# A change to a kernel

A Trainium2 kernel in raw Bass. Each change is traced through the code before it is run; then its result is given, and at the end why.

## The inputs

The reference program's inputs, by name, type and shape:

~~~text
x: float32 [8, 256, 128]
ctx_1024: float32 [8, 64, 128]
L0_attn_W_Q: float32 [16, 64, 128]
L0_attn_W_K: float32 [16, 64, 128]
L0_attn_W_V: float32 [16, 64, 128]
L0_attn_W_O: float32 [16, 128, 64]
L0_xattn_Wq: float32 [128, 128]
L0_xattn_bq: float32 [128]
L0_xattn_Wk: float32 [128, 128]
L0_xattn_bk: float32 [128]
L0_xattn_Wv: float32 [128, 128]
L0_xattn_bv: float32 [128]
L0_xattn_Wo: float32 [128, 128]
L0_xattn_bo: float32 [128]
L0_ffn_router_w: float32 [128, 14]
L0_ffn_rms_w: float32 [14, 128]
L0_ffn_w1: float32 [14, 128, 256]
L0_ffn_w2: float32 [14, 256, 128]
L0_ffn_rms_w_s: float32 [2, 128]
L0_ffn_w1_s: float32 [2, 128, 256]
L0_ffn_w2_s: float32 [2, 256, 128]
L1_attn_W_q: float32 [512, 128]
L1_attn_W_k: float32 [512, 128]
L1_attn_W_v: float32 [128, 128]
L1_attn_W_alpha_w: float32 [512, 128]
L1_attn_W_alpha_b: float32 [512]
L1_attn_W_o: float32 [128, 128]
L1_xattn_Wq: float32 [128, 128]
L1_ffn_router_w: float32 [64, 128]
L1_ffn_e_bias: float32 [64]
L1_ffn_Wg: float32 [64, 128, 64]
L1_ffn_Wu: float32 [64, 128, 64]
L1_ffn_Wd: float32 [64, 64, 128]
L1_ffn_SWg: float32 [128, 128]
L1_ffn_SWu: float32 [128, 128]
L1_ffn_SWd: float32 [128, 128]
~~~

## The kernel

This version passes the check below. Parts that the changes do not touch are left out, as marked.

~~~python
import math
from contextlib import ExitStack
import numpy as np
import concourse.bass as bass
from concourse import mybir
from concourse.alu_op_type import AluOpType as ALU
ACT = mybir.ActivationFunctionType
AX = mybir.AxisListType
F32 = mybir.dt.float32
F32R = mybir.dt.float32r
ds = bass.ds
B, S, D = 8, 256, 128
N = B * S
T = N // 128
SC = 64
CH = 512
NC_ = N // CH
H0, DH = 16, 64
PAIRS = H0 // 2
HX, DX = 16, 8
# ... lines 21 to 23 left out
LN_EPS, RMS_EPS, EPS = 1e-5, 1.1920929e-07, 1e-8
BIG = 1e30
def decoder_program(nc, a, out):
    CTX_PE = {"ck_ready": 1, "cv_ready": 2, "kn_ready": 3, "gt_ready": 4, "g2_ready": 5, "ke_ready": 6, "ve_ready": 7, "kk_ready": 8}
    CTX_ACT = {"ck_exp": 1, "cv_done": 2, "wq_hi": 3, "g2_done": 11, "ke_done": 12, "ve_done": 13, "kk_done": 14}
    CTX_DVE = {"ck_pos": 1, "ck_done": 2, "kn_sum": 3, "gbt_done": 4, "wq_lo": 5, "wr_split": 7}
# ... lines 30 to 32 left out
    def sem(name):
        if name not in sems:
            sems[name] = ctx.enter_context(nc.semaphore(name))
        return sems[name]
    def sb(name, shape, dt=F32, scope=ctx):
        return scope.enter_context(nc.sbuf_tensor(name, shape, dt))
    with ctx:
        PS = ctx.enter_context(nc.psum_tensor("PS", [128, 8 * CH], F32))
        def bank(n, w=CH, k=1):
            return PS[:, n * CH:n * CH + (k - 1) * CH + w]
        Xp = sb("Xp", [128, (B + 1) * S])
        X = Xp[:, S:].rearrange("p (t d) -> p t d", d=D)
        XTh = sb("XTh", [128, N], F32R)
        XTl = sb("XTl", [128, N], F32R)
        ident = sb("ident", [128, 128])
        blockones = sb("blockones", [128, 128])
        sel2 = sb("sel2", [128, 72], F32R)
        cmask = sb("cmask", [128, 2 * 128])
        ones = sb("ones", [128, 128])
        scratch = sb("scratch", [128, 16])
# ... lines 53 to 58 stand in the diff
        ctxT = sb("ctxT", [128, B * SC])
        halfones = sb("halfones", [128, 2])
        wx = sb("wx", [128, 4, 128])
        bq = sb("bq", [128, 1])
        brow = sb("brow", [1, 3 * 128])
        G2 = sb("G2", [128, B, 128])
        wqh = sb("wqh", [128, 128], F32R)
        wql = sb("wql", [128, 128], F32R)
# ... lines 67 to 118 left out
        EQ = sb("EQ", [128, N], F32, sbs)
        RQ = sb("RQ", [128, N], F32, sbs)
        Q = sb("Q", [128, N], F32, sbs)
        SQ = sb("SQ", [128, N], F32, sbs)
        sbs.close()
        sc = ExitStack()
        XS = sb("XS", [128, T, 128], F32, sc)
# ... lines 126 to 222 left out
        def scores(par, q):
            r, h = q // 2, q % 2
            c = (2 * par + r) * CH + h * (128 if r == 0 else 256)
# ... lines 226 to 266 stand in the diff
            sp.dma_start(wx[:, :, :], a["wx"]).then_inc(sem("ctx_in"), 16)
            sp.dma_start(brow[:, :], a["brow"]).then_inc(sem("ctx_in"), 16)
            sp.dma_start(bq[:, :], a["bq"]).then_inc(sem("ctx_in"), 16)
# ... lines 270 to 272 left out
            sp.dma_start(X, a["x"]).then_inc(sem("x_in"), 16)
            sp.dma_start(wr_in[:, :], a["wr0"]).then_inc(sem("wr_in"), 16)
            for name, dst in (("wd", wd_in), ("abias", abias), ("wo1", wo1), ("wqe", wqe), ("wr1", wr1_in),
                              ("ebias", ebias), ("wsh", wsh)):
                sp.dma_start(dst[tuple([slice(None)] * len(dst.shape))], a[name]).then_inc(sem("l1_in"), 16)
            sp.wait_ge(sem("x_added"), NC_)
# ... lines 279 to 283 left out
            sp.wait_ge(sem("x_added"), 2 * NC_ + NC_)
# ... lines 285 to 289 left out
                sp.wait_ge(sem("ln_x"), 5 * T + 4 * c + 4)
# ... lines 291 to 293 left out
        def _(pool):
# ... lines 295 to 317 left out
            pool.wait_ge(sem("ctx_dve"), CTX_DVE["ck_done"])
            pool.tensor_tensor(csq[:, :, :], ck[:, :, :], ck[:, :, :], ALU.mult).then_inc(sem("ctx_pool"), 1)
            pool.wait_ge(sem("ctx_dve"), CTX_DVE["kn_sum"])
            pool.tensor_tensor(kn[:, :], kn[:, :], neghalf[:, 0:B], ALU.pow).then_inc(sem("ctx_pool"), 1)
            def divide(g, k):
                slot, par = (k - 1) % 4, (k - 1) % 2
                pool.wait_ge(sem("rl_done"), g + 1)
                for r, w in ((0, 128), (1, 256)):
                    v = P[:, slot, 256 * r:256 * r + 2 * w].rearrange("p (h c) -> p h c", h=2)
                    f = rl[:, par, 2 * r:2 * r + 2].rearrange("p (h o) -> p h o", o=1).to_broadcast([128, 2, w])
                    last = pool.tensor_tensor(v, v, f, ALU.mult)
                last.then_inc(sem("norm_done"), 1)
            with pool.Fori(0, B // 2) as i:
# ... lines 331 to 354 stand in the diff
            pool.memset(Hf[:, 3, :], 0.0).then_inc(sem("h_done"), 2)
# ... lines 356 to 365 left out
            with pool.Fori(0, E0 // 2) as i:
                for s in range(2):
                    e = i * 2 + s
                    pool.wait_ge(sem(f"w_in{s}"), i * 16 + 16)
                    pool.tensor_tensor(W0[s][:, 0:HID], W0[s][:, 0:HID], rw[:, ds(e, 1)].to_broadcast([128, HID]),
                                       ALU.mult).then_inc(sem("w_scaled"), 1)
                    pool.wait_ge(sem("w_scaled"), e + 1)
                    pool.wait_ge(sem("down_done"), i * 16 + 11 + 8 * s)
                    pool.tensor_tensor(W0h[s][:, :], W0[s][:, :], ones[:, 0:1].to_broadcast([128, 2 * HID]),
                                       ALU.mult).then_inc(sem("w_rounded"), 1)
# ... lines 376 to 382 stand in the diff
                pool.tensor_tensor(ZR[:, t, :], ZR[:, t, :], ZA[:, t, :], ALU.add).then_inc(sem("z_sp"), 1)
# ... lines 384 to 394 left out
            def floor_terms(g, par):
                pool.wait_ge(sem("sgn_done"), g + 1)
                pool.wait_ge(sem("abs_done"), g + 1)
                pool.tensor_tensor(dfb[par][:, :], dfb[par][:, :], sgb[:, :], ALU.mult).then_inc(sem("signed_done"), 1)
# ... lines 399 to 401 left out
                pool.tensor_tensor(later(gb[par]), later(dfb[par]), later(r0b[par]), ALU.add).then_inc(sem("floor_done"), 1)
# ... lines 403 to 413 stand in the diff
            pool.memset(FH[:, 3, :], 0.0).then_inc(sem("fh_done"), 1)
# ... lines 415 to 422 left out
            with pool.Fori(0, E1 // 4) as i:
                for s in range(2):
# ... lines 425 to 427 left out
                    pool.tensor_tensor(W3h[s][:, :], W3[s][:, :], ones[:, 0:1].to_broadcast([128, 384]), ALU.mult).then_inc(sem("f_rounded"), 1)
                    pool.tensor_copy(fsel[s][:, :, :], sel2[:, ds(j * 2, 2)].rearrange("p (e o) -> p e o", o=1)
# ... lines 430 to 436 stand in the diff
            act.activation(ce[:, :, :], bank(0).rearrange("p (a d) -> p a d", a=4), ACT.Exp).then_inc(sem("ctx_act"), 1)
            act.wait_ge(sem("ctx_pe"), CTX_PE["cv_ready"])
            act.activation(cv[:, :, :], bank(1).rearrange("p (a d) -> p a d", a=4), ACT.Copy).then_inc(sem("ctx_act"), 1)
            act.activation(wqh[:, :], wx[:, 3, :], ACT.Copy).then_inc(sem("ctx_act"), 1)
            act.wait_ge(sem("ctx_pool"), CTX_POOL["kn_done"])
            act.wait_ge(sem("ctx_pe"), CTX_PE["g2_ready"])
            for b in range(B):
                src = bank(5 + b % 2)[:, b // 2 * 128:b // 2 * 128 + 128]
                act.activation(G2[:, b, :], src, ACT.Copy, scale=kn[:, b:b + 1]).then_inc(sem("ctx_act"), 1)
            act.wait_ge(sem("ctx_pe"), CTX_PE["ke_ready"])
            act.activation(kTe[:, :], bank(0), ACT.Copy).then_inc(sem("ctx_act"), 1)
# ... lines 448 to 451 left out
            for n in range(8):
                act.wait_ge(sem("fold"), n + 1)
                dst = (NVh if n < 4 else Mh)[:, n % 4 * CH:n % 4 * CH + CH]
# ... lines 455 to 461 left out
            def exps(g, k):
                par, slot = (k - 1) % 2, (k - 1) % 4
                for q in range(4):
                    c, w = piece(q)
                    act.wait_ge(sem("masked"), g * 4 + q + 1)
                    last = act.activation(P[:, slot, c:c + w], P[:, slot, c:c + w], ACT.Exp, scale=-1.0,
                                          bias=mn[:, par, q:q + 1], accum_out=ls[:, par, q:q + 1])
                last.then_inc(sem("exp_done"), 1)
            with act.Fori(0, B // 2) as i:
                for k in range(STEPS):
                    g = i * STEPS + k
                    act.wait_ge(sem("u_ready"), g + 1)
                    act.activation(Uh[:, :], UB, ACT.Copy).then_inc(sem("u_hi"), 1)
# ... lines 475 to 477 left out
                    act.activation(VO[:, t, 4 * q4:4 * q4 + 4, :], UB, ACT.Copy).then_inc(sem("vo_done"), 1)
# ... lines 479 to 500 stand in the diff
            act.wait_ge(sem("lg_sub"), 1)
            act.activation(Lg[:, :, :], Lg[:, :, :], ACT.Exp).then_inc(sem("lg_exp"), 1)
            for c in range(NC_):
                act.wait_ge(sem("gates_T"), c + 1)
                act.activation(SELT[:, c * CH:c * CH + CH], bank(4 + c), ACT.Copy).then_inc(sem("gates_out"), 1)
            def round_h(U, k):
                act.wait_ge(sem("h_done"), U + 2)
                act.activation(HH[:, (k - 1) % 4, :], Hf[:, (k - 1) % 4, :], ACT.Copy).then_inc(sem("hh_done"), 1)
            with act.Fori(0, E0 // 2) as i:
# ... lines 510 to 515 left out
            round_h(E0 * 8, 0)
# ... lines 517 to 523 stand in the diff
                    if t >= 2:
                        act.wait_ge(sem("pr_done"), t - 1)
                    act.activation(QS[:, t % 2, :], bank(4 + t % 2), ACT.Copy).then_inc(sem("qs_done"), 1)
# ... lines 527 to 529 left out
                    act.activation(ZA[:, t, :], ZA[:, t, :], ACT.Exp, scale=-1.0).then_inc(sem("z_exp"), 1)
                for t in range(first, end):
                    act.wait_ge(sem("z_exp"), t + 1)
                    act.activation(ZA[:, t, :], ZA[:, t, :], ACT.Ln, bias=1.0).then_inc(sem("z_ln"), 1)
            act.wait_ge(sem("ea_arg"), 1)
            act.activation(ea[:, :], ea[:, :], ACT.Exp).then_inc(sem("e_ab"), 1)
            act.activation(eb[:, :], eb[:, :], ACT.Exp).then_inc(sem("e_ab"), 1)
            def head_selector(b, slot):
                src = (sel2[:, ds(b, 64)] if not isinstance(b, int) else sel2[:, b:b + 64]).bitcast(F32)
# ... lines 539 to 542 left out
            with act.Fori(0, B // 2) as i:
                for k in range(2):
                    g = i * 2 + k
                    act.wait_ge(sem("scan2_done"), g + 1)
                    for r in range(4):
                        act.wait_ge(sem("w_bc"), g * 4 + r + 1)
                        act.activation(Wb[k][:, r * CH:r * CH + CH], bank(r % 2), ACT.Copy).then_inc(sem("w_copied"), 1)
# ... lines 550 to 552 left out
                    act.wait_ge(sem("scan1_done"), g + 2)
# ... lines 554 to 568 stand in the diff
            act.wait_ge(sem("logits_T"), 1 + 1)
            act.activation(SCo[:, :, :], bank(4, CH, 2).rearrange("p (t e) -> p t e", e=E1), ACT.Exp, scale=-1.0).then_inc(sem("f_exp"), 1)
            for c in range(NC_):
# ... lines 572 to 576 left out
                act.activation(FHH[:, c % 2, :], FH[:, c % 2, :], ACT.Copy).then_inc(sem("sh_hh"), 1)
            for c in range(NC_):
                act.wait_ge(sem("gates_T"), NC_ + c + 1)
                act.activation(SELT1[:, c * CH:c * CH + CH], bank(4 + c), ACT.Copy).then_inc(sem("gates_out"), 1)
            def round_f(U, k):
                act.wait_ge(sem("fh_done"), U + 1)
                act.activation(FHH[:, (k - 1) % 4, :], FH[:, (k - 1) % 4, :], ACT.Copy).then_inc(sem("fhh_done"), 1)
            act.wait_ge(sem("sh_down"), NC_)
            with act.Fori(0, E1 // 4) as i:
# ... lines 586 to 591 left out
            round_f(E1 * 2, 0)
# ... lines 593 to 598 stand in the diff
            dve.memset(sel2[:, 64:72].bitcast(F32), 0.0)
            dve.tensor_tensor(sel2[:, 0:64], ident[:, 0:64], ident[:, 64:128], ALU.add).then_inc(sem("sel2_done"), 1)
            dve.tensor_reduce(halfones[:, :], ident[:, :].rearrange("p (a c) -> p a c", a=2), AX.X, ALU.add).then_inc(sem("halves"), 1)
            dve.wait_ge(sem("ctx_act"), CTX_ACT["ck_exp"])
            dve.tensor_scalar(ck[:, :, :], bank(0).rearrange("p (a d) -> p a d", a=4), 0.0, None, ALU.max).then_inc(sem("ctx_dve"), 1)
            dve.wait_ge(sem("ctx_pool"), CTX_POOL["ck_neg"])
            dve.wait_ge(sem("ctx_dve"), CTX_DVE["ck_pos"])
            dve.tensor_tensor(ck[:, :, :], ck[:, :, :], ce[:, :, :], ALU.add).then_inc(sem("ctx_dve"), 1)
            dve.wait_ge(sem("ctx_pe"), CTX_PE["kn_ready"])
            dve.tensor_scalar(kn[:, :], bank(2, B), float(S), None, ALU.mult).then_inc(sem("ctx_dve"), 1)
# ... lines 609 to 611 left out
                              ALU.mult).then_inc(sem("ctx_dve"), 1)
            dve.wait_ge(sem("ctx_act"), CTX_ACT["wq_hi"])
            dve.tensor_tensor(wql[:, :], wx[:, 3, :], wqh[:, :].bitcast(F32), ALU.subtract).then_inc(sem("ctx_dve"), 1)
            dve.wait_ge(sem("wr_in"), 16)
            dve.wait_ge(sem("wr_zero"), 2)
            dve.tensor_copy(wrh[:, 0:E0R], wr_in[:, :]).then_inc(sem("ctx_dve"), 1)
            dve.wait_ge(sem("ctx_dve"), CTX_DVE["wr_split"] - 1)
            dve.tensor_tensor(wrl[:, 0:E0R], wr_in[:, :], wrh[:, 0:E0R].bitcast(F32), ALU.subtract).then_inc(sem("ctx_dve"), 1)
# ... lines 620 to 654 left out
            def mask_and_max(g, k):
# ... lines 656 to 658 left out
                for q in range(4):
                    c, w = piece(q)
                    dve.tensor_tensor_reduce(out=P[:, slot, c:c + w], in0=scores(par, q), in1=cmask[:, 256 - w:256],
                                             scale=1.0, scalar=3e38, op0=ALU.add, op1=ALU.min,
# ... lines 663 to 690 left out
            invert(G, 0)
# ... lines 692 to 720 stand in the diff
            bc = lambda v, w: v.rearrange("p (t o) -> p t o", o=1).to_broadcast([128, T, w])
            dve.tensor_tensor(Lg[:, :, :], bank(0, 256).rearrange("p (t e) -> p t e", e=16)[:, :, 0:E0R],
                              bc(lm[:, :], E0R), ALU.mult).then_inc(sem("g_step"), 1)
            dve.wait_ge(sem("g_step"), 2)
            dve.tensor_reduce(lz[:, :], Lg[:, :, :], AX.X, ALU.max).then_inc(sem("g_step"), 1)
            dve.wait_ge(sem("g_step"), 3)
            dve.tensor_tensor(Lg[:, :, :], Lg[:, :, :], bc(lz[:, :], E0R), ALU.subtract).then_inc(sem("lg_sub"), 1)
            dve.wait_ge(sem("lg_exp"), 1)
            dve.tensor_reduce(lm[:, :], Lg[:, :, :], AX.X, ALU.add).then_inc(sem("g_step"), 1)
# ... lines 730 to 758 left out
            dve.tensor_tensor(GI[:, :, 64:64 + E0R], Lg[:, :, :], GI[:, :, 0:E0R].bitcast(F32), ALU.subtract).then_inc(sem("gates_split"), 1)
            def rest_h(U, k):
                dve.wait_ge(sem("hh_done"), U + 1)
                dve.tensor_tensor(HL[:, (k - 1) % 4, :], Hf[:, (k - 1) % 4, :], HH[:, (k - 1) % 4, :].bitcast(F32),
                                  ALU.subtract).then_inc(sem("hl_done"), 1)
            with dve.Fori(0, E0 // 2) as i:
                for k in range(16):
# ... lines 766 to 768 left out
                    dve.wait_ge(sem("sg_done"), U + 3)
# ... lines 770 to 778 stand in the diff
                                  ZR[:, first:end, :].rearrange("p t (h d) -> p (t h) d", h=H1), AX.X, ALU.add).then_inc(sem("ab_sums"), 1)
            def signed_values(c):
                cc = slice(c * CH, c * CH + CH)
                dve.wait_ge(sem("dv_ready"), c + 1)
                dve.tensor_scalar(VS[:, cc], bank(c % 2), 0.0, 2 * EPS, ALU.is_ge, ALU.mult).then_inc(sem("vp_done"), 1)
                dve.wait_ge(sem("vp_done"), 2 * c + 1)
                dve.scalar_tensor_tensor(VP[:, cc], bank(c % 2), EPS, VS[:, cc], ALU.subtract, ALU.add).then_inc(sem("vp_done"), 1)
# ... lines 786 to 802 left out
            for n, scale in ((1, 1.0 / math.sqrt(64)), (0, -1.0)):
                src = ABs[:, n, :, :].rearrange("p (b r) h -> p r h b", r=2)
# ... lines 805 to 841 left out
            with dve.Fori(0, B // 2) as i:
                for k in range(2):
                    g = i * 2 + k
                    dve.wait_ge(sem("diff_done"), g + 1)
                    for r in range(4):
                        dve.wait_ge(sem("u_bc"), g * 4 + r + 2)
                        v = VP[:, ds(g * S, S)].rearrange("p (o t) -> p o t", o=1).to_broadcast([128, 2, S])
                        dve.tensor_tensor(qb[:, r * CH:r * CH + CH].rearrange("p (h t) -> p h t", h=2),
                                          bank(2).rearrange("p (h t) -> p h t", h=2), v, ALU.mult).then_inc(sem("qr_done"), 1)
# ... lines 851 to 854 left out
                    dve.tensor_tensor_scan(r0b[k][:, :], Wb[k][:, :], qb[:, :], 0.0, ALU.mult, ALU.add).then_inc(sem("scan1_done"), 1)
                    dve.wait_ge(sem("scan1_done"), g + 2)
                    dve.scalar_tensor_tensor(dfb[k][:, :], qb[:, :], -2.0, r0b[k][:, :], ALU.mult, ALU.add).then_inc(sem("diff_done"), 1)
                    last_scan(g, k)
# ... lines 859 to 868 stand in the diff
            dve.tensor_tensor(sev[:, :, 0, :], sc_[:, :, 0, :], cmask[:, 128:192].rearrange("p (o s) -> p o s", o=1)
                              .to_broadcast([128, B, SC]), ALU.subtract).then_inc(sem("es_step"), 1)
            dve.tensor_copy(sev[:, :, 1, :], sc_[:, :, 1, :]).then_inc(sem("es_step"), 1)
            dve.wait_ge(sem("es_step"), 2)
            dve.tensor_reduce(em[:, :], SE[:, :, :], AX.X, ALU.max).then_inc(sem("es_step"), 1)
            dve.wait_ge(sem("es_step"), 3)
            dve.tensor_tensor(SE[:, :, :], SE[:, :, :], bc(em[:, :], SC), ALU.subtract).then_inc(sem("es_step"), 1)
            dve.wait_ge(sem("e_exp"), 1)
            dve.tensor_reduce(em[:, :], SE[:, :, :], AX.X, ALU.add).then_inc(sem("es_step"), 1)
            dve.wait_ge(sem("es_step"), 5)
# ... lines 879 to 889 stand in the diff
                ins.then_inc(sem("f_step"), 1)
                dve.wait_ge(sem("f_step"), nf[0])
            dve.wait_ge(sem("f_exp"), 1)
            link(dve.tensor_scalar(SCo[:, :, :], SCo[:, :, :], 1.0, None, ALU.add))
            link(dve.reciprocal(SCo[:, :, :], SCo[:, :, :]))
            link(dve.tensor_tensor(SF[:, :, :], SCo[:, :, :], ebias[:, :].rearrange("p (o e) -> p o e", o=1)
                                   .to_broadcast([128, T, E1]), ALU.add))
# ... lines 897 to 943 left out
            def rest_f(U, k):
                dve.wait_ge(sem("fhh_done"), U + 1)
                dve.tensor_tensor(FHL[:, (k - 1) % 4, :], FH[:, (k - 1) % 4, :], FHH[:, (k - 1) % 4, :].bitcast(F32),
                                  ALU.subtract).then_inc(sem("fhl_done"), 1)
            dve.wait_ge(sem("sh_hl"), NC_)
            dve.wait_ge(sem("sh_down"), NC_)
            with dve.Fori(0, E1 // 4) as i:
                for k in range(8):
# ... lines 952 to 954 left out
                    dve.tensor_tensor(FU[:, k % 2, :], FG[:, k % 2, :], bank(6), ALU.mult).then_inc(sem("ft_done"), 1)
                    rest_f(U, k)
                    dve.wait_ge(sem("ft_done"), U + 3)
# ... lines 958 to 965 stand in the diff
            pe.wait_ge(sem("consts"), 5)
            for n in range(2):
                for p in range(4):
                    dst = bank(n)[:, p * 128:p * 128 + 128]
                    pe.matmul(dst, ctxT[:, p * 128:p * 128 + 128], wx[:, n, :], start=True, stop=False)
                    last = pe.matmul(dst, ones[0:1, :], brow[0:1, n * 128:n * 128 + 128], start=False, stop=True)
# ... lines 972 to 977 left out
            pe.wait_ge(sem("ctx_dve"), CTX_DVE["ck_done"])
# ... lines 979 to 984 left out
            pe.wait_ge(sem("ctx_dve"), CTX_DVE["gbt_done"])
# ... lines 986 to 1006 left out
            def mm3(dst, l, r, start=True, stop=True, skip=False):
                pe.matmul(dst, l[0], r[0], start=start, stop=False, skip_group_check=skip)
                pe.matmul(dst, l[0], r[1], start=False, stop=False, skip_group_check=skip)
                return pe.matmul(dst, l[1], r[0], start=False, stop=stop, skip_group_check=skip)
# ... lines 1011 to 1024 left out
            def weighted_sums(g, k, turn=None):
# ... lines 1026 to 1029 left out
                for h in range(2):
                    for dst, blk, half in ((0, 0, 0), (128, 1, 0), (128, 2, 1)):
                        first = p == 0 and h == 0 and dst == 0
# ... lines 1033 to 1039 left out
            with pe.Fori(0, B // 2) as i:
                for k in range(STEPS):
# ... lines 1042 to 1052 left out
                    mm3(UB, (xh[b][:, t * 128:t * 128 + 128], xl[b][:, t * 128:t * 128 + 128]),
                        (NVh[:, q4 * CH:q4 * CH + CH], NVl[:, q4 * CH:q4 * CH + CH])).then_inc(sem("vo_ready"), 1)
                    par = k % 2
                    mm3(bank(2 * par, 256), (xh[b][:, 0:128], xl[b][:, 0:128]),
                        (Uh[:, :].rearrange("p (h c) -> p h c", h=2)[:, :, 0:128],
                         Ul[:, :].rearrange("p (h c) -> p h c", h=2)[:, :, 0:128]))
                    mm3(bank(2 * par + 1), (xh[b][:, 128:256], xl[b][:, 128:256]),
                        (Uh[:, :], Ul[:, :])).then_inc(sem("s_ready"), 1)
            for k in range(3):
# ... lines 1062 to 1090 stand in the diff
            last.then_inc(sem("logits_T"), 1)
            pe.wait_ge(sem("gates_split"), 1)
            for t in range(T):
                last = pe.transpose(bank(4 + t // 4)[:, t % 4 * 128:t % 4 * 128 + 128], GI[:, t, :].bitcast(F32), ident[:, :])
                if t % 4 == 3:
                    last.then_inc(sem("gates_T"), 1)
            def residual(done):
                for t in range(T):
                    pe.matmul(bank(t // 4)[:, t % 4 * 128:t % 4 * 128 + 128], X[:, t, :], ident[:, :],
# ... lines 1100 to 1110 left out
            with pe.Fori(0, E0 // 2) as i:
                for k in range(16):
                    s, c, n = k // 8, k // 2 % 4, k % 2
                    cc = slice(c * CH, c * CH + CH)
# ... lines 1115 to 1119 left out
                    w = slice(n * 128, n * 128 + 128)
                    mm3(bank(6 + n), (W0h[s][:, w], W0l[s][:, w]), (XTh[:, cc], XTl[:, cc])).then_inc(sem("up_ready"), 1)
                    down(U, k)
                    if n == 0:
                        pe.matmul(bank(4 + c % 2), esel[s][:, :], SELT[:, cc], start=True, stop=True).then_inc(sem("gb_ready"), 1)
            for k in range(3):
                down(E0 * 8 + k, k)
            for t in range(T):
                pe.wait_ge(sem("experts_out"), t // 4 + 1)
# ... lines 1129 to 1135 stand in the diff
                pe.wait_ge(sem("ln_lo"), 2 * NC_ + max(t // 4 + 1, 3 + p if t < 2 else 0))
                for n, (b0, what, free) in enumerate(((4, "dq_ready", "qs_done"), (2, "dk_ready", "pr_done"),
# ... lines 1138 to 1140 left out
                    w = slice(n * CH, n * CH + CH)
                    if n == 2:
                        pe.matmul(bank(b0 + p), onesr[:, :], abr[:, :], start=True, stop=False)
                    mm3(bank(b0 + p), (XTh[:, tok], XTl[:, tok]), (wdh[:, w], wdl[:, w]), start=n < 2).then_inc(sem(what), 1)
                if t % 4 == 3:
                    c = t // 4
                    cc = slice(c * CH, c * CH + CH)
# ... lines 1148 to 1158 left out
            def product(g, col, src, w, done, first=False):
                for t in range(2):
                    dst = PS[:, ds(g * S + col + t * 128, 128)] if not isinstance(g, int) else PS[:, g * S + col + t * 128:g * S + col + t * 128 + 128]
# ... lines 1162 to 1174 left out
            with pe.Fori(0, B // 2) as i:
                for k in range(2):
                    g = i * 2 + k
                    pe.wait_ge(sem("dsel_done"), g + 1)
                    for r in range(4):
                        pe.wait_ge(sem("w_copied"), g * 4 + r + 1)
                        for h in range(2):
                            last = pe.matmul(bank(r % 2)[:, h * S:h * S + S], dsel[k][:, 2 * r + h, :], WUr[:, 0, :], start=True, stop=True)
                        last.then_inc(sem("w_bc"), 1)
                        pe.wait_ge(sem("qr_done"), g * 4 + r + 1)
                        for h in range(2):
                            last = pe.matmul(bank(2)[:, h * S:h * S + S], dsel[k][:, 2 * r + h, :], WUr[:, 1, :], start=True, stop=True)
                        last.then_inc(sem("u_bc"), 1)
                    states_product(g, k)
                    floors_product(g, k)
# ... lines 1190 to 1196 stand in the diff
                last = pe.matmul(bank(4 + t // 8)[:, t % 8 * SC:t % 8 * SC + SC], XTf[:, t * 128:t * 128 + 128], KK[:, b * SC:b * SC + SC],
                                 start=True, stop=True)
            last.then_inc(sem("es_ready"), 1)
            pe.wait_ge(sem("e_prob"), 1)
            for t in range(T):
                last = pe.transpose(bank(t // 4)[0:64, t % 4 * 128:t % 4 * 128 + 128], SE[:, t, :], ident[:, :])
                if t % 4 == 3:
                    last.then_inc(sem("e_T"), 1)
            for t in range(T):
                pe.wait_ge(sem("e_pt"), t // 4 + 1)
                last = pe.matmul(bank(4 + t // 4)[:, t % 4 * 128:t % 4 * 128 + 128], PE_T[:, t * 128:t * 128 + 128], vE[:, t // 2, :],
# ... lines 1208 to 1218 stand in the diff
            last.then_inc(sem("logits_T"), 1)
            residual(None)
            def shared_down(c):
                pe.wait_ge(sem("sh_hl"), c + 1)
                mm3(bank(c), (wshh[:, 256:384], wshl[:, 256:384]), (FHH[:, c % 2, :], FHL[:, c % 2, :]),
                    start=False, skip=True).then_inc(sem("sh_down"), 1)
            for c in range(NC_):
                cc = slice(c * CH, c * CH + CH)
                if c:
                    pe.wait_ge(sem("sh_sg"), c)
                mm3(bank(6), (wshh[:, 0:128], wshl[:, 0:128]), (XTh[:, cc], XTl[:, cc])).then_inc(sem("sh_g"), 1)
# ... lines 1230 to 1247 left out
            with pe.Fori(0, E1 // 4) as i:
                for k in range(8):
                    s, c = k // 4, k % 4
                    cc = slice(c * CH, c * CH + CH)
# ... lines 1252 to 1268 left out
                    last.then_inc(sem("experts_T"), 1)
def host_layout(v):
    f = np.ascontiguousarray
    x, c = v["x"].reshape(N, D), v["ctx_1024"].reshape(B * SC, D)
    tiles = lambda m: m.reshape(-1, 128, m.shape[-1]).transpose(1, 0, 2)
# ... lines 1274 to 1303 left out
~~~

## The check

Each version is built for the chip and then run in the instruction-level simulator with its race detector on. The run must end, and the outputs must be finite and agree with the reference within bounds. A version can fail by a data race, a semaphore race, a deadlock, NaN or inf, wrong values, a read of memory that it has not written, or a refusal by the build. The simulator fills memory that was never written with NaN and refuses most reads of bytes that still belong to an earlier tile.

## Change 1, to the kernel above

~~~diff
--- before.py
+++ after.py
@@ -53,6 +53,8 @@
         st = sb("st", [128, T, 6])
         mv = sb("mv", [128, T, 2])
         rs = sb("rs", [128, T])
+        nm = sb("nm", [128, T])
+        nb = sb("nb", [128, T])
         rs2 = sb("rs2", [128, T])
         ms = sb("ms", [128, T])
         neghalf = sb("neghalf", [128, T])
@@ -226,41 +228,50 @@
             return PS[:, c:c + (128 if r == 0 else 256)]
         PTP = bank(4, CH, 2).rearrange("p (a c) -> p a c", a=2)[:, :, 0:384]
         UB, OB = bank(6), bank(7)
+        def sum_bank(t):
+            return bank(4 + t // 4)[:, t % 4 * 128:t % 4 * 128 + 128]
         STEPS = 2 * PAIRS
-        def ln_pool(pool, n):
-            pool.wait_ge(sem("ln_mv"), T * (n + 1))
-            pool.tensor_scalar(ms[:, :], mv[:, :, 1], LN_EPS, None, ALU.add).then_inc(sem("ln_ms"), 1)
-            pool.wait_ge(sem("ln_ms"), n + 1)
-            pool.tensor_tensor(rs[:, :], ms[:, :], neghalf[:, :], ALU.pow).then_inc(sem("ln_rs"), 1)
-        def ln_vector(dve, n, src=None):
-            src = src or (lambda t: X[:, t, :])
-            for t in range(T):
-                dve.bn_stats(st[:, t, :], src(t)).then_inc(sem("ln_st"), 1)
-            for t in range(T):
+        def tiles(c):
+            return range(4 * c, 4 * c + 4)
+        def ln_stats(dve, n, c, src=None):
+            for t in tiles(c):
+                dve.bn_stats(st[:, t, :], src(t) if src else X[:, t, :]).then_inc(sem("ln_st"), 1)
+            for t in tiles(c):
                 dve.wait_ge(sem("ln_st"), T * n + t + 1)
-                dve.bn_aggr(mv[:, t, :], st[:, t, :]).then_inc(sem("ln_mv"), 1)
-            dve.wait_ge(sem("ln_rs"), n + 1)
-            for t in range(T):
-                dve.tensor_scalar(X[:, t, :], src(t), mv[:, t, 0:1], rs[:, t:t + 1],
-                                  ALU.subtract, ALU.mult).then_inc(sem("ln_x"), 1)
-        def ln_lo(dve, n):
-            with dve.Fori(0, NC_) as c:
-                dve.wait_ge(sem("ln_hi"), NC_ * n + c + 1)
-                dve.tensor_tensor(XTl[:, ds(c * CH, CH)], PS[:, ds(c * CH, CH)],
-                                  XTh[:, ds(c * CH, CH)].bitcast(F32), ALU.subtract).then_inc(sem("ln_lo"), 1)
-        def ln_tensor(pe, n, src=None, ready=None):
-            for t in range(T):
-                if ready:
-                    pe.wait_ge(sem(ready), t + 1)
-                else:
-                    pe.wait_ge(sem("ln_x"), T * n + t + 1)
-                r = pe.transpose(bank(t // 4)[:, t % 4 * 128:t % 4 * 128 + 128], (src or X)[:, t, :], ident[:, :])
-                if t % 4 == 3:
-                    r.then_inc(sem("ln_T"), 1)
-        def ln_hi(act, n):
-            with act.Fori(0, NC_) as c:
-                act.wait_ge(sem("ln_T"), NC_ * n + c + 1)
-                act.activation(XTh[:, ds(c * CH, CH)], PS[:, ds(c * CH, CH)], ACT.Copy).then_inc(sem("ln_hi"), 1)
+                last = dve.bn_aggr(mv[:, t, :], st[:, t, :])
+            last.then_inc(sem("ln_mv"), 1)
+        def ln_factors(pool, n, c):
+            cc, k = slice(4 * c, 4 * c + 4), NC_ * n + c + 1
+            pool.wait_ge(sem("ln_mv"), k)
+            pool.tensor_scalar(ms[:, cc], mv[:, cc, 1], LN_EPS, None, ALU.add).then_inc(sem("ln_ms"), 1)
+            pool.tensor_scalar(nm[:, cc], mv[:, cc, 0], -1.0, None, ALU.mult).then_inc(sem("ln_ms"), 1)
+            pool.wait_ge(sem("ln_ms"), 2 * k)
+            pool.tensor_tensor(rs[:, cc], ms[:, cc], neghalf[:, cc], ALU.pow).then_inc(sem("ln_rs"), 1)
+            pool.wait_ge(sem("ln_rs"), k)
+            pool.tensor_tensor(nb[:, cc], nm[:, cc], rs[:, cc], ALU.mult).then_inc(sem("ln_nb"), 1)
+        def ln_norm(act, n, c, src=None):
+            act.wait_ge(sem("ln_nb"), NC_ * n + c + 1)
+            for t in tiles(c):
+                act.activation(X[:, t, :], src(t) if src else X[:, t, :], ACT.Identity, scale=rs[:, t:t + 1],
+                               bias=nb[:, t:t + 1]).then_inc(sem("ln_x"), 1)
+        def ln_transpose(pe, n, c, src=None, ready=None):
+            for t in tiles(c):
+                pe.wait_ge(sem(ready or "ln_x"), t + 1 if ready else T * n + t + 1)
+                last = pe.transpose(bank(c)[:, t % 4 * 128:t % 4 * 128 + 128], (src or X)[:, t, :], ident[:, :])
+            last.then_inc(sem("ln_T"), 1)
+        def ln_hi(act, n, c):
+            act.wait_ge(sem("ln_T"), NC_ * n + c + 1)
+            act.activation(XTh[:, c * CH:c * CH + CH], bank(c), ACT.Copy).then_inc(sem("ln_hi"), 1)
+        def ln_lo(dve, n, c):
+            dve.wait_ge(sem("ln_hi"), NC_ * n + c + 1)
+            dve.tensor_tensor(XTl[:, c * CH:c * CH + CH], bank(c), XTh[:, c * CH:c * CH + CH].bitcast(F32),
+                              ALU.subtract).then_inc(sem("ln_lo"), 1)
+        def in_turn(first, second, behind):
+            for c in range(NC_ + behind):
+                if c < NC_:
+                    first(c)
+                if c >= behind:
+                    second(c - behind)
         @block.sync
         def _(sp):
             sp.dma_start(ctxT[:, :], a["ctxT"]).then_inc(sem("ctx_in"), 16)
@@ -331,24 +342,22 @@
                 for k in range(STEPS):
                     divide(i * STEPS + k, k)
             divide(B * PAIRS, 0)
-            ln_pool(pool, 0)
-            for c in range(NC_):
-                cc = slice(c * CH, c * CH + CH)
-                pool.wait_ge(sem("q_exp"), c + 1)
-                pool.tensor_scalar(EQ[:, cc], EQ[:, cc], 1.0, -1.0, ALU.min, ALU.add).then_inc(sem("q_neg"), 1)
+            for c in range(NC_):
+                ln_factors(pool, 0, c)
             for c in range(NC_):
                 cc = slice(c * CH, c * CH + CH)
                 pool.wait_ge(sem("q_elu"), c + 1)
                 pool.tensor_tensor(SQ[:, cc], Q[:, cc], Q[:, cc], ALU.mult).then_inc(sem("q_sq"), 1)
-            ln_pool(pool, 1)
-            pool.wait_ge(sem("ln_rs"), 2)
-            pool.tensor_tensor(ms[:, :], mv[:, :, 1], rs[:, :], ALU.mult).then_inc(sem("rms"), 1)
-            pool.wait_ge(sem("rms"), 1)
-            pool.tensor_tensor(ms[:, :], ms[:, :], rs[:, :], ALU.mult).then_inc(sem("rms"), 1)
-            pool.wait_ge(sem("rms"), 2)
-            pool.tensor_scalar(ms[:, :], ms[:, :], RMS_EPS, None, ALU.add).then_inc(sem("rms"), 1)
-            pool.wait_ge(sem("rms"), 3)
-            pool.tensor_tensor(rs2[:, :], ms[:, :], neghalf[:, :], ALU.pow).then_inc(sem("rms"), 1)
+            for c in range(NC_):
+                cc = slice(4 * c, 4 * c + 4)
+                ln_factors(pool, 1, c)
+                pool.tensor_tensor(ms[:, cc], mv[:, cc, 1], rs[:, cc], ALU.mult).then_inc(sem("rms"), 1)
+                pool.wait_ge(sem("rms"), 4 * c + 1)
+                pool.tensor_tensor(ms[:, cc], ms[:, cc], rs[:, cc], ALU.mult).then_inc(sem("rms"), 1)
+                pool.wait_ge(sem("rms"), 4 * c + 2)
+                pool.tensor_scalar(ms[:, cc], ms[:, cc], RMS_EPS, None, ALU.add).then_inc(sem("rms"), 1)
+                pool.wait_ge(sem("rms"), 4 * c + 3)
+                pool.tensor_tensor(rs2[:, cc], ms[:, cc], neghalf[:, cc], ALU.pow).then_inc(sem("rms"), 1)
             pool.memset(GI[:, :, :].bitcast(F32), 0.0).then_inc(sem("gi_zero"), 1)
             pool.memset(G20[:, :, :], -1.0).then_inc(sem("g20_init"), 1)
             pool.memset(RPL[:, :, :], -1.0).then_inc(sem("g20_init"), 1)
@@ -376,7 +385,8 @@
                     pool.tensor_copy(esel[s][:, :], sel2[:, ds(e, 1)].to_broadcast([128, 128]).bitcast(F32R)).then_inc(sem("w_sel"), 1)
                     pool.wait_ge(sem("w_rounded"), e + 1)
                     pool.tensor_tensor(W0l[s][:, :], W0[s][:, :], W0h[s][:, :].bitcast(F32), ALU.subtract).then_inc(sem("w_split"), 1)
-            ln_pool(pool, 2)
+            for c in range(NC_):
+                ln_factors(pool, 2, c)
             for t in range(T):
                 pool.wait_ge(sem("z_ln"), t + 1)
                 pool.wait_ge(sem("z_pos"), t + 1)
@@ -403,11 +413,13 @@
             with pool.Fori(0, B // 2) as i:
                 for k in range(2):
                     floor_terms(i * 2 + k, k)
-            ln_pool(pool, 3)
+            for c in range(NC_):
+                ln_factors(pool, 3, c)
             pool.wait_ge(sem("es_step"), 5 + 1)
             pool.tensor_tensor(SE[:, :, :], SE[:, :, :], el[:, :].rearrange("p (t o) -> p t o", o=1).to_broadcast([128, T, SC]),
                                ALU.mult).then_inc(sem("e_prob"), 1)
-            ln_pool(pool, 4)
+            for c in range(NC_):
+                ln_factors(pool, 4, c)
             pool.wait_ge(sem("x_added"), 2 * NC_ + NC_)
             pool.memset(GS[:, :, :], NEG).then_inc(sem("f_init"), 1)
             pool.memset(FR[:, :, :], NEG).then_inc(sem("f_init"), 1)
@@ -430,7 +442,8 @@
                                      .to_broadcast([128, 2, 64])).then_inc(sem("f_sel"), 1)
                     pool.wait_ge(sem("f_rounded"), j + 1)
                     pool.tensor_tensor(W3l[s][:, :], W3[s][:, :], W3h[s][:, :].bitcast(F32), ALU.subtract).then_inc(sem("f_split"), 1)
-            ln_pool(pool, 5)
+            for c in range(NC_):
+                ln_factors(pool, 5, c)
         @block.scalar
         def _(act):
             act.wait_ge(sem("ctx_pe"), CTX_PE["ck_ready"])
@@ -479,22 +492,23 @@
                     if k in (4, 12):
                         split_x(i * 2 + (1 if k == 4 else 2), 1 if k == 4 else 0)
             exps(B * PAIRS, 0)
-            ln_hi(act, 0)
+            in_turn(lambda c: ln_norm(act, 0, c), lambda c: ln_hi(act, 0, c), 1)
             for c in range(NC_):
                 act.wait_ge(sem("q_ready"), c + 1)
-                act.activation(EQ[:, c * CH:c * CH + CH], bank(c), ACT.Exp, bias=bq[:, 0:1]).then_inc(sem("q_exp"), 1)
+                act.activation(EQ[:, c * CH:c * CH + CH], bank(4 + c), ACT.Exp, bias=bq[:, 0:1]).then_inc(sem("q_exp"), 1)
             for c in range(NC_):
                 act.wait_ge(sem("q_norm"), c + 1)
-                act.wait_ge(sem("q_neg"), NC_)
-                act.wait_ge(sem("q_elu"), c + 1)
-                act.activation(EQ[:, c * CH:c * CH + CH], bank(4 + c), ACT.Ln, scale=float(DX)).then_inc(sem("q_ln"), 1)
+                act.activation(RQ[:, c * CH:c * CH + CH], bank(c), ACT.Ln, scale=float(DX)).then_inc(sem("q_ln"), 1)
+            for c in range(NC_):
                 act.wait_ge(sem("q_ln"), c + 1)
-                act.activation(EQ[:, c * CH:c * CH + CH], EQ[:, c * CH:c * CH + CH], ACT.Exp, scale=-0.5).then_inc(sem("q_inv"), 1)
-            act.wait_ge(sem("rms"), 4)
-            for t in range(T):
-                act.wait_ge(sem("ln_x"), T + t + 1)
-                act.activation(XS[:, t, :], X[:, t, :], ACT.Copy, scale=rs2[:, t:t + 1]).then_inc(sem("xs_done"), 1)
-            ln_hi(act, 1)
+                act.activation(RQ[:, c * CH:c * CH + CH], RQ[:, c * CH:c * CH + CH], ACT.Exp, scale=-0.5).then_inc(sem("q_inv"), 1)
+            def norm_and_scale(c):
+                ln_norm(act, 1, c)
+                act.wait_ge(sem("rms"), 4 * c + 4)
+                for t in tiles(c):
+                    act.wait_ge(sem("ln_x"), T + t + 1)
+                    act.activation(XS[:, t, :], X[:, t, :], ACT.Copy, scale=rs2[:, t:t + 1]).then_inc(sem("xs_done"), 1)
+            in_turn(norm_and_scale, lambda c: ln_hi(act, 1, c), 1)
             for c in range(NC_):
                 act.wait_ge(sem("router_T"), c + 1)
                 act.activation(LT[:, c * CH:c * CH + CH], bank(4 + c)[0:16, :], ACT.Copy).then_inc(sem("router_out"), 1)
@@ -517,7 +531,7 @@
             for c in range(NC_):
                 act.wait_ge(sem("down_done"), E0 * 8 + 3 + 16)
                 act.activation(OT[:, c * CH:c * CH + CH], bank(c), ACT.Copy).then_inc(sem("experts_out"), 1)
-            ln_hi(act, 2)
+            in_turn(lambda c: ln_norm(act, 2, c, sum_bank), lambda c: ln_hi(act, 2, c), 1)
             for first, end in SP_GROUPS:
                 for t in range(first, end):
                     act.wait_ge(sem("dq_ready"), t + 1)
@@ -554,15 +568,16 @@
                     act.activation(sgb[:, :], r0b[k][:, :], ACT.Sign, bias=tiny[:, 0:1]).then_inc(sem("sgn_done"), 1)
                     act.wait_ge(sem("diff_done"), g + 2)
                     act.activation(dfb[k][:, :], dfb[k][:, :], ACT.Abs).then_inc(sem("abs_done"), 1)
-            for c in range(NC_):
+            def transposed(c):
                 act.wait_ge(sem("ln_T"), 3 * NC_ + c + 1)
                 act.activation(XTf[:, c * CH:c * CH + CH], bank(c), ACT.Copy).then_inc(sem("ln_hi"), 1)
+            in_turn(lambda c: ln_norm(act, 3, c), transposed, 1)
             act.wait_ge(sem("es_step"), 3 + 1)
             act.activation(SE[:, :, :], SE[:, :, :], ACT.Exp).then_inc(sem("e_exp"), 1)
             for c in range(NC_):
                 act.wait_ge(sem("e_T"), c + 1)
                 act.activation(PE_T[:, c * CH:c * CH + CH], bank(c)[0:64, :], ACT.Copy).then_inc(sem("e_pt"), 1)
-            ln_hi(act, 4)
+            in_turn(lambda c: ln_norm(act, 4, c), lambda c: ln_hi(act, 4, c), 1)
             for c in range(NC_):
                 act.wait_ge(sem("router_T"), NC_ + c + 1)
                 act.activation(FL[:, c * CH:c * CH + CH], bank(4 + c)[0:64, :], ACT.Copy).then_inc(sem("router_out"), 1)
@@ -593,6 +608,8 @@
             act.wait_ge(sem("fdown_done"), E1 * 2 + 2 + 8)
             for c in range(NC_):
                 act.activation(OT1[:, c * CH:c * CH + CH], bank(c), ACT.Copy).then_inc(sem("experts_out"), 1)
+            for c in range(NC_):
+                ln_norm(act, 5, c, sum_bank)
         @block.vector
         def _(dve):
             dve.wait_ge(sem("consts"), 5)
@@ -692,29 +709,28 @@
             copy_pt(G + 1, 1)
             add_out(B, G + 2)
             dve.wait_ge(sem("acc_free"), B + 2)
-            ln_vector(dve, 0)
-            ln_lo(dve, 0)
-            for c in range(NC_):
+            in_turn(lambda c: ln_stats(dve, 0, c), lambda c: ln_lo(dve, 0, c), 2)
+            for c in range(NC_):
+                cc = slice(c * CH, c * CH + CH)
                 dve.wait_ge(sem("q_exp"), c + 1)
-                dve.tensor_scalar(RQ[:, c * CH:c * CH + CH], bank(c), bq[:, 0:1], 0.0, ALU.add, ALU.max).then_inc(sem("q_pos"), 1)
-            for c in range(NC_):
-                cc = slice(c * CH, c * CH + CH)
-                dve.wait_ge(sem("q_pos"), c + 1)
+                dve.tensor_scalar(EQ[:, cc], EQ[:, cc], 1.0, -1.0, ALU.min, ALU.add).then_inc(sem("q_neg"), 1)
                 dve.wait_ge(sem("q_neg"), c + 1)
-                dve.tensor_tensor(Q[:, cc], EQ[:, cc], RQ[:, cc], ALU.add).then_inc(sem("q_elu"), 1)
+                dve.scalar_tensor_tensor(Q[:, cc], bank(4 + c), bq[:, 0:1], EQ[:, cc], ALU.add, ALU.max).then_inc(sem("q_elu"), 1)
             for c in range(NC_):
                 cc = slice(c * CH, c * CH + CH)
                 dve.wait_ge(sem("q_sq"), c + 1)
                 dve.wait_ge(sem("q_inv"), c + 1)
-                dve.tensor_tensor(Q[:, cc], Q[:, cc], EQ[:, cc], ALU.mult).then_inc(sem("q_done"), 1)
-            for c in range(NC_):
+                dve.tensor_tensor(Q[:, cc], Q[:, cc], RQ[:, cc], ALU.mult).then_inc(sem("q_done"), 1)
+            def add_bank(c, b):
+                x = Xp[:, S + c * CH:S + c * CH + CH]
+                dve.tensor_tensor(x, x, bank(b), ALU.add).then_inc(sem("x_added"), 1)
+            def add_query_out(c):
                 dve.wait_ge(sem("b_out"), c + 1)
-                x = Xp[:, S + c * CH:S + c * CH + CH]
-                dve.tensor_tensor(x, x, bank(c), ALU.add).then_inc(sem("x_added"), 1)
-            dve.wait_ge(sem("x_added"), NC_)
-            ln_vector(dve, 1)
-            ln_lo(dve, 1)
-            dve.wait_ge(sem("rms"), 4)
+                add_bank(c, 4 + c)
+                dve.wait_ge(sem("x_added"), c + 1)
+                ln_stats(dve, 1, c)
+            in_turn(add_query_out, lambda c: ln_lo(dve, 1, c), 2)
+            dve.wait_ge(sem("rms"), 4 * NC_)
             dve.reciprocal(lm[:, :], rs2[:, :]).then_inc(sem("g_step"), 1)
             dve.wait_ge(sem("g_step"), 1)
             dve.wait_ge(sem("logits_T"), 1)
@@ -770,9 +786,10 @@
                     dve.tensor_tensor(Hf[:, k % 4, :], SG[:, k % 2, :], bank(4 + k // 2 % 2), ALU.mult).then_inc(sem("h_done"), 1)
                     rest_h(U, k)
             rest_h(E0 * 8, 0)
-            dve.wait_ge(sem("experts_T"), NC_)
-            ln_vector(dve, 2, lambda t: bank(4 + t // 4)[:, t % 4 * 128:t % 4 * 128 + 128])
-            ln_lo(dve, 2)
+            def sums_stats(c):
+                dve.wait_ge(sem("experts_T"), c + 1)
+                ln_stats(dve, 2, c, sum_bank)
+            in_turn(sums_stats, lambda c: ln_lo(dve, 2, c), 2)
             def softplus_sums(first, end):
                 dve.wait_ge(sem("z_sp"), end)
                 dve.tensor_reduce(ABs[:, 0, first:end, :].rearrange("p t h -> p (t h)"),
@@ -859,10 +876,9 @@
             last_scan(B, 0)
             dve.wait_ge(sem("y1_done"), B + 3)
             for c in range(NC_):
-                x = Xp[:, S + c * CH:S + c * CH + CH]
-                dve.tensor_tensor(x, x, bank(4 + c), ALU.add).then_inc(sem("x_added"), 1)
-            dve.wait_ge(sem("x_added"), NC_ + NC_)
-            ln_vector(dve, 3)
+                add_bank(c, 4 + c)
+                dve.wait_ge(sem("x_added"), NC_ + c + 1)
+                ln_stats(dve, 3, c)
             dve.wait_ge(sem("es_ready"), 1)
             sc_ = bank(4, CH, 2).rearrange("p (b r s) -> p b r s", b=B, r=2)
             sev = SE[:, :, :].rearrange("p (b r) s -> p b r s", r=2)
@@ -879,11 +895,13 @@
             dve.reciprocal(el[:, :], em[:, :]).then_inc(sem("es_step"), 1)
             for c in range(NC_):
                 dve.wait_ge(sem("e_out"), c + 1)
-                x = Xp[:, S + c * CH:S + c * CH + CH]
-                dve.tensor_tensor(x, x, bank(4 + c), ALU.add).then_inc(sem("x_added"), 1)
-            dve.wait_ge(sem("x_added"), 2 * NC_ + NC_)
-            ln_vector(dve, 4)
-            ln_lo(dve, 4)
+                add_bank(c, 4 + c)
+                dve.wait_ge(sem("x_added"), 2 * NC_ + c + 1)
+                ln_stats(dve, 4, c)
+                if c >= 2:
+                    ln_lo(dve, 4, c - 2)
+            ln_lo(dve, 4, 2)
+            ln_lo(dve, 4, 3)
             nf = [0]
             def link(ins):
                 nf[0] += 1
@@ -958,8 +976,9 @@
                     dve.wait_ge(sem("fgb_ready"), U + 1)
                     dve.tensor_tensor(FH[:, k % 4, :], FU[:, k % 2, :], bank(7), ALU.mult).then_inc(sem("fh_done"), 1)
             rest_f(E1 * 2, 0)
-            dve.wait_ge(sem("experts_T"), NC_ + NC_)
-            ln_vector(dve, 5, lambda t: bank(4 + t // 4)[:, t % 4 * 128:t % 4 * 128 + 128])
+            for c in range(NC_):
+                dve.wait_ge(sem("experts_T"), NC_ + c + 1)
+                ln_stats(dve, 5, c, sum_bank)
         @block.tensor
         def _(pe):
             pe.wait_ge(sem("ctx_in"), 64)
@@ -1062,29 +1081,29 @@
                 if k < 2:
                     transposes(B * PAIRS + k, k)
                 weighted_sums(B * PAIRS + k, k)
-            ln_tensor(pe, 0)
-            pe.wait_ge(sem("ctx_dve"), CTX_DVE["wq_lo"])
-            for c in range(NC_):
+            def project_query(c):
                 cc = slice(c * CH, c * CH + CH)
                 pe.wait_ge(sem("ln_lo"), c + 1)
-                mm3(bank(c), (wqh[:, :], wql[:, :]), (XTh[:, cc], XTl[:, cc])).then_inc(sem("q_ready"), 1)
+                mm3(bank(4 + c), (wqh[:, :], wql[:, :]), (XTh[:, cc], XTl[:, cc])).then_inc(sem("q_ready"), 1)
+            pe.wait_ge(sem("ctx_dve"), CTX_DVE["wq_lo"])
+            in_turn(lambda c: ln_transpose(pe, 0, c), project_query, 2)
             for c in range(NC_):
                 pe.wait_ge(sem("q_sq"), c + 1)
-                pe.matmul(bank(4 + c), blockones[:, :], SQ[:, c * CH:c * CH + CH], start=True, stop=True).then_inc(sem("q_norm"), 1)
+                pe.matmul(bank(c), blockones[:, :], SQ[:, c * CH:c * CH + CH], start=True, stop=True).then_inc(sem("q_norm"), 1)
             for c in range(NC_):
                 pe.wait_ge(sem("q_done"), c + 1)
-                for t in range(4 * c, 4 * c + 4):
-                    dst = bank(c)[:, t % 4 * 128:t % 4 * 128 + 128]
+                for t in tiles(c):
+                    dst = bank(4 + c)[:, t % 4 * 128:t % 4 * 128 + 128]
                     pe.matmul(dst, Q[:, t * 128:t * 128 + 128], G2[:, t // 2, :], start=True, stop=False)
                     last = pe.matmul(dst, ones[0:1, :], brow[0:1, 256:384], start=False, stop=True)
                 last.then_inc(sem("b_out"), 1)
-            pe.wait_ge(sem("x_added"), NC_)
-            ln_tensor(pe, 1, XS, "xs_done")
-            pe.wait_ge(sem("ctx_dve"), CTX_DVE["wr_split"])
-            for c in range(NC_):
+            def gate_logits(c):
                 cc = slice(c * CH, c * CH + CH)
                 pe.wait_ge(sem("ln_lo"), NC_ + c + 1)
+                pe.wait_ge(sem("x_added"), c + 1)
                 mm3(bank(4 + c), (wrh[:, :], wrl[:, :]), (XTh[:, cc], XTl[:, cc])).then_inc(sem("router_T"), 1)
+            pe.wait_ge(sem("ctx_dve"), CTX_DVE["wr_split"])
+            in_turn(lambda c: ln_transpose(pe, 1, c, XS, "xs_done"), gate_logits, 2)
             for t in range(T):
                 pe.wait_ge(sem("router_out"), t // 4 + 1)
                 last = pe.transpose(bank(0)[:, t * 16:t * 16 + 16], LT[:, t * 128:t * 128 + 128], ident[0:16, 0:16])
@@ -1129,7 +1148,8 @@
                 last = pe.transpose(bank(4 + t // 4)[:, t % 4 * 128:t % 4 * 128 + 128], OT[:, t * 128:t * 128 + 128], ident[:, :])
                 if t % 4 == 3:
                     last.then_inc(sem("experts_T"), 1)
-            ln_tensor(pe, 2)
+            for c in range(NC_):
+                ln_transpose(pe, 2, c)
             pe.wait_ge(sem("l1_split"), 5)
             for t in range(T):
                 p, tok = t % 2, slice(t * 128, t * 128 + 128)
@@ -1190,7 +1210,8 @@
             states_product(B, 0)
             floors_product(B, 0)
             floors_product(B + 1, 1)
-            ln_tensor(pe, 3)
+            for c in range(NC_):
+                ln_transpose(pe, 3, c)
             for t in range(T):
                 pe.wait_ge(sem("ln_hi"), 3 * NC_ + t // 4 + 1)
                 b = t // 2
@@ -1208,11 +1229,11 @@
                                  start=True, stop=True)
                 if t % 4 == 3:
                     last.then_inc(sem("e_out"), 1)
-            ln_tensor(pe, 4)
-            for c in range(NC_):
+            def router_logits(c):
                 cc = slice(c * CH, c * CH + CH)
                 pe.wait_ge(sem("ln_lo"), 3 * NC_ + c + 1)
                 mm3(bank(4 + c), (wr1h[:, :], wr1l[:, :]), (XTh[:, cc], XTl[:, cc])).then_inc(sem("router_T"), 1)
+            in_turn(lambda c: ln_transpose(pe, 4, c), router_logits, 2)
             for t in range(T):
                 pe.wait_ge(sem("router_out"), NC_ + NC_)
                 last = pe.transpose(bank(4 + t // 8)[:, t % 8 * E1:t % 8 * E1 + E1], FL[:, t * 128:t * 128 + 128], ident[0:64, 0:64])
~~~

### Trace

1. Hunks in order.
- New SBUF `nm`, `nb` (64 bytes per partition each).
- The LN helpers become per chunk: `ln_stats` (DVE), `ln_factors` (Pool), `ln_norm` (ACT, Identity with `rs`, `nb`), `ln_transpose`, `ln_hi`, `ln_lo`, `in_turn`. `ln_mv` now counts 1 per chunk, `ln_ms` 2, `ln_rs` 1, `ln_nb` 1, `ln_x` 1 per tile.
- Pool: the `q_neg` loop goes, `rms` counts 4 per chunk, and LN calls are replaced for n=0..5.
- ACT: norms join all six layers; query exp reads bank 4+c; Ln reads bank c into `RQ`; `XS` is written per chunk.
- DVE: `EQ` clamp, fused ELU into `Q`, adds from bank 4+c, stats per chunk.
- PE: projection and `b_out` go to bank 4+c, `q_norm` to bank c; transposes and router products are interleaved.

2. Counts of `ln_factors`. k = 4n+c+1. Call (0,0): `ln_ms` reaches 2, wait 2. Call (1,2): k=7, fourteen increments, wait 14. Call (5,3): k=24, wait 48. `ln_mv` comes from the last `bn_aggr` of each chunk, so 24 in all. Each aggr waits `T * n + t + 1` on `ln_st`; for (1,2), t=8 asks for 25, and 28 have been issued by then. `ln_x` ends at 96, and SP's last wait is 5*16+4*3+4 = 96. These agree.

3. Does one increment on the last `bn_aggr` cover the other three? The Trainium skill (PSUM page) calls the VectorE queue strict FIFO, and engine-attached increments fire on completion. On Pool, the core-to-core warning concerns reads across partitions; `ms`, `nm`, `rs` and `nb` stay in their own partitions and carry waits anyway: `ln_ms` before pow, `ln_rs` before the `nb` product.

4. Can `rs`, `nb` or `mv` be overwritten while still read? `ln_factors(1,0)` needs stats(1,0), which needs `b_out` 1; PE issues that only after transposes that waited all 16 `ln_x`, so ACT's layer 0 reads are over. In layer 1, `mv` is also read by the first `rms` product, but layer 2 stats wait `experts_T`, far behind `xs_done`, which waits `rms`. Layers 3 to 5 follow PE work that waited the previous `ln_x`. No overlap.

5. Cycle in layer 0? DVE: s0 s1 s2 lo0 s3 lo1 lo2 lo3. ACT: n0 n1 hi0 n2 hi1 n3 hi2 hi3. PE: t0 t1 t2 q0 t3 q1 q2 q3. lo0 needs hi0, which needs t0 and follows n1, which needs s1. t2 needs n2, which needs s2 and follows hi0. q0 needs lo0. s3 follows lo0; n3 needs s3 and hi1; t3 follows q0. Every arrow points back, so all four chunks drain.

6. Banks of the query section. Projection c writes bank 4+c. Banks 4, 5 (PTP), 6 (UB) and 7 (OB) held attention data; the DVE reads printed (`copy_pt`, `add_out`) and ACT's UB copies precede those engines' LN work, which the projection needs. ACT exp reads bank 4+c, and DVE reads it after `q_exp`. `q_norm` writes bank c after `q_sq`, which follows `q_elu`, and DVE issues that after all four `ln_lo`. `b_out` overwrites bank 4+c after `q_done`, behind all ELU reads. `gate_logits` overwrites it again, and `pe.wait_ge(sem("x_added"), c + 1)` covers the add. ACT and DVE never meet in one bank.

7. Is the ELU the same? For x>0, `EQ`=min(e^x,1)-1=0 and the max gives x. For x<0, e^x-1 exceeds x, so the max gives it. In the arithmetic alone, overflow to inf is cut by min. The fused instruction has one PSUM tensor, one SBUF tensor and a [P,1] scalar, all starting at partition 0: legal. `EQ` is waited through `q_neg`. `RQ` is now first written by ACT Ln and reread after `q_ln`; DVE reads it after `q_inv`. Pool's read of `Q` is over at `q_sq`, before the in-place product. No printed wait on `q_pos` remains.

8. `XS` reuses bytes of the closed `sbs` scope and is now written while PE still reads `Q` chunks 1 to 3. Does it lie on `Q`? Both are 8 KiB. All `EQ`, `RQ` reads on DVE precede add_query_out(0), since the `q_done` loop is issued first; PE has read all of `SQ` by the last `q_norm`. Only `Q` would be exposed. `XS` is the first tile printed after the close, so it takes the scope's base, while `Q` stands behind at least `EQ` and `RQ`, 16 KiB higher. Stacked placement keeps them apart; the opening of `sbs` is in omitted lines. GI's memset follows `ln_factors(1,3)`, which needs `b_out` 4, so it comes after every `Q` read.

9. Layer 1 order. ACT: norm_and_scale(0), (1), hi0... Chunk c waits `rms` 4c+4, and Pool issues exactly four per chunk. `XS` copies wait `ln_x` 16+t+1. PE's transpose waits `xs_done`. lo0 sits after add_query_out(2), which needs only `b_out` 3, finished independently. `lm` waits `rms` 16. No cycle. ACT's write of `XTh` chunk 0 comes after all layer 0 projections.

10. Layer 2. `ln_norm` reads bank 4+c after stats of the same bank; `experts_T` c+1 guards PE's write. PE later writes bank 4+p and 2+p: t=0 waits `ln_lo` 11, t=1 waits 12, covering banks 2 and 3; ACT's reads of banks 4 to 7 are covered because PE's transposes waited all `ln_x` of this layer. The third base bank is in omitted lines, with the same wait in front. `X` is overwritten only after the residual matmuls feeding OT.

11. Layer 3: `x_added` 4+c+1 before stats. `transposed` raises `ln_hi` from 12 to 16, matching PE's wait. Score matmuls into banks 4 and 5 follow 16 `ln_x`, so the DVE adds are finished. Layer 4: DVE a0 a1 a2 lo0 a3 lo1 lo2 lo3; `ln_hi` wait 17 and `ln_lo` 13 agree. `router_logits(0)` overwrites bank 4 after lo(4,0), which DVE issues after add 0. Transposes into bank c follow ACT's `e_pt` copies, which precede its norms. Layer 5: ACT copies OT1, then norms bank 4+c after `experts_T`-driven stats; no DVE reader remains.

12. Operands. Identity with scale and bias pointers is an ordinary ACTIVATE, func(scale*in+bias), and identity is filler in every table set per the Trainium skill's ScalarE page. `x*rs - mean*rs` equals the old formula up to rounding. `nb` is written before use via `ln_nb`. Semaphores: `ln_nb` in, `q_pos` out. Growth is 128 bytes; the total cannot be formed.

13. Weighing: no printed line yields a race, a cycle or a wrong count. The riskiest new access is ACT's early `XS` write beside PE's reads of `Q`, closed by the declaration order in step 8. Among the banks it is `gate_logits` into 4+c, closed by its `x_added` wait. Remaining doubt lies in omitted lines that might wait on old `ln_mv` or `rms` counts. The forecast is a pass.

Verdict before the run: it passes the check (chance of passing: 85 in 100).

### Result

The version passed the check.

## Why change 1 passed

A near version deadlocked:

~~~text
DeadlockException: Deadlock detected!
simulate(): machine quiescent with 75 timeline(s) still parked — deadlock:
  core 0 I-1145: parked on SemWait { wait: SyncWait { sync_type: semaphore, id: 176, ant_name: Some("q_ready"), wait_mode: sem_ge_imm, wait_value: Some(1), wait_reg: None }, receive_overhead_ns: 8 }
  core 0 I-2241: parked on SemWait { wait: SyncWait { sync_type: semaphore, id: 175, ant_name: Some("ln_hi"), wait_mode: sem_ge_imm, wait_value: Some(2), wait_reg: None }, receive_overhead_ns: 7 }
[cut]
~~~

From that version to this one:

~~~diff
--- before.py
+++ after.py
@@ -493,9 +493,8 @@
                         split_x(i * 2 + (1 if k == 4 else 2), 1 if k == 4 else 0)
             exps(B * PAIRS, 0)
-            def hi_and_exp(c):
-                ln_hi(act, 0, c)
+            in_turn(lambda c: ln_norm(act, 0, c), lambda c: ln_hi(act, 0, c), 1)
+            for c in range(NC_):
                 act.wait_ge(sem("q_ready"), c + 1)
                 act.activation(EQ[:, c * CH:c * CH + CH], bank(4 + c), ACT.Exp, bias=bq[:, 0:1]).then_inc(sem("q_exp"), 1)
-            in_turn(lambda c: ln_norm(act, 0, c), hi_and_exp, 1)
             for c in range(NC_):
                 act.wait_ge(sem("q_norm"), c + 1)
~~~

The easiest place to break is layer 0, where three queues interleave. PE runs `in_turn(lambda c: ln_transpose(pe, 0, c), project_query, 2)`, so the first projection is issued only after the transposes of chunk 2. Those wait for `ln_x` 9, which ACT's norm of chunk 2 produces. ACT must therefore reach that norm without waiting for a projection.

The passing lines do this: `in_turn(lambda c: ln_norm(act, 0, c), lambda c: ln_hi(act, 0, c), 1)` ends before the separate loop that waits on `q_ready`.

The near version put that wait inside `hi_and_exp`. ACT issued norms 0 and 1 and the high part of chunk 0, then parked on `q_ready` 1. The message shows that wait in I-1145. PE could not issue projection 0, because it stood before the transposes of chunk 2 (likely parked on `ln_x` 9; that line is not printed). The second parked wait, `ln_hi` 2 in I-2241, fits DVE's `ln_lo(dve, 0, 1)`: it needs ACT's next high part, which is behind the parked wait.

The rule comes from the code: each queue meets its waits in program order, so a lag of 2 on PE forbids ACT a projection wait after only two norms.

On a chip. No chip run of this version is shown, and a pass in the simulator leaves that open.

The trace in hindsight. The forecast was right. Step 5 decided it: it wrote out the DVE, ACT and PE orders of layer 0 and found every arrow pointing back. A recount gives the same orders, with the first projection behind the transposes of chunk 2 and no `q_ready` wait among ACT's norms. Recounts agree: `ln_st` 25 against 28 issued, `ln_ms` 48, `ln_x` 96, `ln_lo` 11 and 12, `ln_hi` 17.

Step 8 rested on left-out lines for the opening of `sbs` and on stacked placement; steps 6 and 10 leaned on unprinted attention reads and a third base bank. The pass settles, for the checker, step 13's doubt about old `ln_mv` or `rms` counts in omitted lines. Step 13 ranked `XS` and `gate_logits` riskiest; the near run points at the order of step 5.

To carry over. When phases of several engines are interleaved by chunk with different lags, write out each queue's order and check that no engine waits for chunk c's product before issuing the chunk c plus lag work that the producer meets first.
